# A change to a kernel

A Trainium2 kernel in raw Bass. Each change is traced through the code before it is run; then its result is given, and at the end why.

## The inputs

The reference program's inputs, by name, type and shape:

~~~text
x: float32 [128, 32, 256]
ctx_768: float32 [128, 257, 192]
L0_xattn_Wq: float32 [256, 512]
L0_xattn_Wk: float32 [192, 512]
L0_xattn_Wv: float32 [192, 512]
L0_xattn_Wo: float32 [512, 256]
L0_xattn_bo: float32 [256]
L0_attn_ln_g: float32 [256]
L0_attn_ln_b: float32 [256]
L0_attn_Wx: float32 [256, 256]
L0_attn_Ww: float32 [256, 256]
L0_attn_bw: float32 [256]
L0_attn_Wk: float32 [256, 256]
L0_attn_Wv: float32 [256, 256]
L0_attn_Wr: float32 [256, 256]
L0_attn_Wo: float32 [256, 256]
L0_ffn_U1: float32 [256, 64]
L0_ffn_V1: float32 [64, 1024]
L0_ffn_b1: float32 [1024]
L0_ffn_U2: float32 [1024, 64]
L0_ffn_V2: float32 [64, 256]
L0_ffn_b2: float32 [256]
~~~

## The kernel

This version passes the check below. Parts that the changes do not touch are left out, as marked.

~~~python
from contextlib import ExitStack
import concourse.bass as bass
import concourse.mybir as mybir
import numpy as np
F32 = mybir.dt.float32
F32R = mybir.dt.float32r
U8 = mybir.dt.uint8
ACT = mybir.ActivationFunctionType
ALU = mybir.AluOpType
AX = mybir.AxisListType
B, S, D = 128, 32, 256
L, C = 257, 192
H, DH = 8, 64
INNER = H * DH
F, R = 1024, 64
G = 8
NG = B // G
T = G * S
P = 128
LP = L + 1
LT = 2
SCALE = DH ** -0.5
EPS = 1e-5
A_MIN = 2.0 ** -25
LEVELS = 4
START = ["WV0", "WV1", "XT", "XT3", "Pf", "q0", "q1", "H0", "H1", "Y1", "Qk0", "Qk1", "q2", "H2", "H3", "Qk2", "Qk3",
         "q3", "Qk4", "Qk5", "XT2", "Qk6", "Qk7", "z"]
AFTER_SCORE = ["Qf"]
FILL1 = [["k"], ["r"], ["v"], ["Sa0", "Sa1"], ["Sa2", "Sa3"], ["Sb0", "Sb1"], ["Sb2", "Sb3"], ["O2"]]
FILL2 = [["Y3"], [], [], [], [], [], [], ["Y2"]]
GAPS = [[["f1", "i1", "f2"], ["i2"], [], ["f3"]],
# ... lines 32 to 38 left out
POOL_HATS = [([], [])] * 2 + [(["r0", "r1"], ["k0"]), (["r2", "k2"], []), (["r3", "k3"], [])] + [([], [])] * 3
HAT_ORDER = [n for before, behind in POOL_HATS for n in before + behind]
HATS = len(HAT_ORDER)
GAP_STEPS = {n for gaps in GAPS for gap in gaps for n in gap if n[0] in "fipbk"}
A_STEPS = {"XT"} | {f"q{p}" for p in range(4)} | {f"Qk{h}" for h in range(H)}
C_STEPS = {f"H{i}" for i in range(4)} | {"XT3", "Pf", "Qf", "Y3"}
BANK_ORDER = START + AFTER_SCORE + [n for b in range(G) for n in FILL1[b] + FILL2[b]]
BANKS = 4
PAIRS = {"Qk0": "Qk1", "Qk2": "Qk3", "Qk4": "Qk5", "Qk6": "Qk7", "H0": "H1", "H2": "H3",
         "Sa0": "Sa1", "Sa2": "Sa3", "Sb0": "Sb1", "Sb2": "Sb3"}
class Group:
    def __init__(self, register, plus):
        self.register, self.plus = register, plus
        self.index = register + plus
    def at(self, per_group, k):
        return self.register * per_group + (self.plus * per_group + k)
class Phase:
    def __init__(self, which, m):
        self.which, self.m = which, m
        self.a, self.b, self.c = {
            "a": (Group(0, 0), None, None), "ab": (Group(0, 1), Group(0, 0), None),
            "abc": (Group(m, 2), Group(m, 1), Group(m, 0)),
            "bc": (None, Group(0, NG - 1), Group(0, NG - 2)), "c": (None, None, Group(0, NG - 1))}[which]
    def group_of(self, name):
        return self.a if name in A_STEPS else self.c if name in C_STEPS else self.b
    def has(self, name):
        return self.group_of(name) is not None
    def before(self, count):
        total = 0
        for which in ("a", "ab", "abc", "bc"):
            if which == self.which:
                return total if which != "abc" else self.m * count(which) + total
            total += count(which) * (NG - 2 if which == "abc" else 1)
        return total
def order_of(which):
    phase = Phase(which, 0)
    return [n for n in BANK_ORDER if phase.has(n)]
def bank_of(phase, name):
    return order_of(phase.which).index(name) % BANKS
def filled(phase, name, k=1):
    bank = bank_of(phase, name)
    here = order_of(phase.which).index(name) // BANKS + k
    return phase.before(lambda which: len(order_of(which)[bank::BANKS])) + here
def y2_before(phase):
    size = {which: len(order_of(which)) for which in ("ab", "abc", "bc")}
    assert size["ab"] % BANKS == size["abc"] % BANKS
    bank = (size["bc" if phase.which == "c" else "abc"] - 1) % BANKS
    return bank, phase.before(lambda which: len(order_of(which)[bank::BANKS]))
class Chain:
    def __init__(self, engine, sem, setup, counts):
        self.engine, self.sem, self.setup, self.counts = engine, sem, setup, counts
        self.k, self.base = 0, 0
    def begin(self, phase):
        self.k = 0
        self.base = phase.before(lambda which: self.counts[which]) + self.setup
    def sign(self, instruction):
        instruction.then_inc(self.sem, 1)
        self.k += 1
        return self.k
    def need(self, k):
        self.engine.wait_ge(self.sem, self.base + k)
    def link(self, instruction):
        self.need(self.sign(instruction))
DVE_SETUP = 2
DVE_LINKS = {"a": 19, "ab": 51, "abc": 54, "bc": 35, "c": 3}
POOL_LINKS = {"a": 0, "ab": 5, "abc": 5, "bc": 5}
def build(nc, a, out):
    with ExitStack() as ctx:
        def sb(name, shape, dt=F32):
            return ctx.enter_context(nc.sbuf_tensor(name, shape, dt))
        def ps(name, shape):
            return ctx.enter_context(nc.psum_tensor(name, shape, F32))
        def sem(name):
            return ctx.enter_context(nc.semaphore(name))
# ... lines 113 to 116 left out
        w2 = sb("w2", [P, 3, 2, D])
        wz = sb("wz", [P, 2, D])
        wo2 = sb("wo2", [P, 2, D])
        u1, u2 = sb("u1", [P, 2, 2 * R]), sb("u2", [P, 8, R])
        v1, v2 = sb("v1", [P, F]), sb("v2", [P, D])
        bo, b2 = sb("bo", [P, D]), sb("b2", [P, D])
        vecs = sb("vecs", [P, 16])
        ident_r = sb("ident_r", [P, P], F32R)
        ident = ident_r[:].bitcast(F32)
        mask = sb("mask", [P, LEVELS, P], U8)
        raw_t = [sb(f"raw_t{i}", [P, 2, LP]) for i in range(2)]
        raw_n = [sb(f"raw_n{i}", [P, LT, C]) for i in range(2)]
        probs = sb("probs", [P, 2, LP])
        tailp = sb("tailp", [P, 2, P], F32R)
        pt = sb("pt", [P, LT, 256])
        ptt = sb("ptt", [P, 256], F32R)
        nmax, rsum, rinv = sb("nmax", [P, 2]), sb("rsum", [P, 2]), sb("rinv", [P, 2])
        cell, eps2 = sb("cell", [1, 1]), sb("eps2", [P, 2])
        tailc = sb("tailc", [P, 4, 256], F32R)
        xin, xb, x12 = (sb(n, [P, 2, D]) for n in ("xin", "xb", "x12"))
        xn = sb("xn", [P, 2, D])
        stats, mv = sb("stats", [P, 2, 6]), sb("mv", [P, 3, 2, 2])
        ve, rstd = sb("ve", [P, 3, 2]), sb("rstd", [P, 4, 2])
        at, vt = sb("at", [P, 2, T]), sb("vt", [P, 2, T])
        fw = sb("fw", [P, 2 * T])
        ob = vt
        s2 = sb("s2", [P, 8, P])
        pf, qf = sb("pf", [P, T]), sb("qf", [P, T])
        KB = 1024
        base = (nc.sbuf_usable_end - 88 * KB) // 32 * 32
        assert nc.sbuf_base <= base, (nc.sbuf_base, base)
        def at_(name, shape, dt, offset):
            return nc.alloc_sbuf_tensor_at(name, shape, dt, offset=base + offset)
# ... lines 150 to 164 left out
        pc = at_("pc", [P, 2, H, T], F32, 48 * KB)
        scores = ps("scores", [P, 2, 512])
        ptp = ps("ptp", [P, LT, 256])
        acc = ps("acc", [P, 2, 256])
        gb = [ps(f"gb{i}", [P, 2, 256]) for i in range(BANKS)]
        wa_in, wb_in, x_in, out_done, scratch_in = (
            sem(n) for n in ("wa_in", "wb_in", "x_in", "out_done", "scratch_in"))
        tailc_in = [sem(f"tailc_in{i}") for i in range(2)]
        ctxt_in = [sem(f"ctxt_in{i}") for i in range(2)]
        ctxn_in = [sem(f"ctxn_in{i}") for i in range(2)]
        bank_filled = [sem(f"bank_filled{i}") for i in range(BANKS)]
        bank_drained = [sem(f"bank_drained{i}") for i in range(BANKS)]
        names = ("wa_ready wz_ready wz_psum tail_split "
                 "scores_ready nmax_ready exp_ready probs_ready tailp_ready tailt_ready ptt_ready pt_ready "
                 "ptev_ready acc_ready pc_ready "
                 "xb_ready ob_ready var_ready rstd_ready xn_ready tanh_ready f_ready "
                 "inv_ready pw_ready hat_ready khat1_ready dve_chain pool_chain").split()
        s = {n: sem(n) for n in names}
        x_v = a["x"].rearrange("(g t p) d -> g p t d", g=NG, p=P)
        out_v = out.rearrange("(g t p) d -> g p t d", g=NG, p=P)
        ctxt_v, ctxn_v = a["ctx_t"], a["ctx_n"]
        scratch = nc.dram_tensor("tail_scratch", [3, B, 256], F32, kind="Internal").ap()
        wk_raw = at_("wk_raw", [P, 4, 256], F32, 24 * KB)
        wxt_raw = at_("wxt_raw", [P, 2, D], F32, 12 * KB)
        ww_raw = at_("ww_raw", [P, 2, D], F32, 14 * KB)
        tail_raw = at_("tail_raw", [P, C], F32, 44 * KB)
        tail3 = at_("tail3", [P, 3, 256], F32R, 48 * KB)
# ... lines 192 to 194 left out
        LOADS_A = [(tail_raw[:], a["ctx_tail"]), (wq[:], a["wq"]), (ident_raw[:], a["ident"]),
                   (wk_raw[:], a["wk"]), (bw_raw[:], a["bw"]), (mask_raw[:], a["mask"])]
        LOADS_B = [(bo[:], a["bo"]), (wo[:], a["wo"]), (wv_w[:], a["wv"]), (wxt_raw[:], a["wxt"]),
# ... lines 198 to 201 left out
        W_A, W_B = 16 * len(LOADS_A), 16 * len(LOADS_B)
        block = ctx.enter_context(nc.Block())
        def turns(engine, body):
            body(Phase("a", 0))
            body(Phase("ab", 0))
            with engine.Fori(0, NG - 2) as m:
                body(Phase("abc", m))
            body(Phase("bc", 0))
            body(Phase("c", 0))
        @block.sync
        def _(sp):
            for dst, src in LOADS_A:
                sp.dma_start(dst, src).then_inc(wa_in, 16)
            def body(ph):
                g = ph.a
                first = ph.which == "a"
                def load_t(b):
                    if not (first and b < 2):
                        sp.wait_ge(s["scores_ready"], g.at(2 * G, 2 * b - 2))
                    sp.dma_start(raw_t[b % 2][:], ctxt_v[g.index * G + b]).then_inc(ctxt_in[b % 2], 16)
                def load_n(b):
                    if not (first and b < 2):
                        sp.wait_ge(s["acc_ready"], g.at(G, b - 1))
                    sp.dma_start(raw_n[b % 2][:], ctxn_v[g.index * G + b]).then_inc(ctxn_in[b % 2], 16)
                def load_tails(pair):
                    if not (first and pair < 2):
                        sp.wait_ge(s["acc_ready"], g.at(G, 2 * pair - 2))
                    i = 2 * (pair % 2)
                    sp.dma_start(tailc[0:3, i:i + 2].bitcast(F32), scratch[:, bass.ds(g.index * G + 2 * pair, 2)])\
                        .then_inc(tailc_in[pair % 2], 16)
                if not first:
                    sp.wait_ge(s["xb_ready"], g.at(1, 0))
                sp.dma_start(xin[:], x_v[g.index]).then_inc(x_in, 16)
                load_t(0)
                load_t(1)
                load_n(0)
                load_n(1)
                if first:
                    sp.wait_ge(scratch_in, 16)
                load_tails(0)
                load_tails(1)
# ... lines 243 to 248 left out
            body(Phase("ab", 0))
            with sp.Fori(0, NG - 2) as m:
                body(Phase("abc", m))
        @block.tensor
        def _(pe):
            mm = nc.tensor.matmul
            def body(ph):
                ga, gp, gc = ph.a, ph.b, ph.c
                taken = []
                def wz_product():
                    pe.wait_ge(wb_in, W_B)
                    for i in range(2):
                        for j in range(2):
                            last = mm(gb[3][:, i], wxt_raw[:, j, i * P:(i + 1) * P], ww_raw[:, j], start=j == 0,
                                      stop=j == 1)
                    last.then_inc(s["wz_psum"], 1)
                if ph.which == "a":
                    pe.wait_ge(s["wa_ready"], 1)
                if ph.which == "ab":
                    pe.wait_ge(s["wz_ready"], 1)
                def tile(name):
                    bank = bank_of(ph, name)
                    taken.append(name)
                    before = filled(ph, name, 0)
                    if not (isinstance(before, int) and before == 0):
                        pe.wait_ge(bank_drained[bank], before)
                    return gb[bank]
                def done(name, last):
                    last.then_inc(bank_filled[bank_of(ph, name)], 1)
                def drained(name):
                    order = order_of(ph.which)
                    ahead = order.index(taken[-1]) - order.index(name) if taken else 0
                    if ahead > 0 and ahead % BANKS == 0:
                        return
                    pe.wait_ge(bank_drained[bank_of(ph, name)], filled(ph, name))
                def turn(name):
                    ln = 0 if name == "XT" else int(name[2]) - 1
                    x_ = xn3 if ln == 2 else xn
                    out_ = tile(name)
                    pe.wait_ge(s["xn_ready"], norms_done(ph, ln))
                    for t in range(2):
                        for c in range(2):
                            last = nc.tensor.transpose(out_[:, c, t * P:(t + 1) * P],
                                                       x_[:, t, c * P:(c + 1) * P], ident)
                    done(name, last)
                def q(p):
                    out_ = tile(f"q{p}")
                    drained("XT")
                    for c in range(2):
                        last = mm(out_[:, 0], wq[:, c, p * P:(p + 1) * P], xt1[:, c], start=c == 0, stop=c == 1)
                    done(f"q{p}", last)
                def qk_heads(p):
                    even, odd = tile(f"Qk{2 * p}"), tile(f"Qk{2 * p + 1}")
                    drained(f"q{p}")
                    for c in range(2):
                        c_ = slice(c * P, (c + 1) * P)
                        last_even = mm(even[:, c], wk[0:64, p, c_], qs[0:64, p], start=True, stop=True)
                        last_odd = mm(odd[:, c], wk[64:128, p, c_], qs[64:128, p], start=True, stop=True)
                    done(f"Qk{2 * p}", last_even)
                    done(f"Qk{2 * p + 1}", last_odd)
                def score(b):
                    pe.wait_ge(ctxt_in[b % 2], ga.at(16 * G // 2, 16 * (b // 2 + 1)))
                    if b == 0:
                        drained("Qk7")
                    if not (ph.which == "a" and b == 0):
                        pe.wait_ge(s["exp_ready"], ga.at(2 * G, 2 * b))
                    if b > 1 or b == 1 and ph.which != "a":
                        pe.wait_ge(s["ptt_ready"], ga.at(G, b - 1))
                    x = raw_t[b % 2]
                    for r in range(2):
                        mm(scores[:, r, 0:L], qk[:, 0, b, r * P:(r + 1) * P], x[:, 0, 0:L], start=True, stop=False)
                    for r in range(2):
                        half = slice(64 * r, 64 * r + 64)
                        last = mm(scores[:, r, 0:L], qk[half, 1, b, r * P:(r + 1) * P], x[half, 1, 0:L],
                                  start=False, stop=True)
                        if b == 0:
                            last.then_inc(s["scores_ready"], 1)
                    if b > 0:
                        turn_tail(b - 1, "scores_ready")
                def turn_tail(b, done_):
                    pe.wait_ge(s["tailp_ready"], ga.at(G, b + 1))
                    for r in range(2):
                        mm(scores[:, r, 384:512], tailp[:, r], ident_r[:], start=True,
                           stop=True).then_inc(s[done_], 1)
                def turn_probs(b):
                    pe.wait_ge(s["probs_ready"], ga.at(G, b + 1))
                    if not (ph.which == "a" and b == 0):
                        pe.wait_ge(s["ptev_ready"], ga.at(G, b))
                    for r in range(2):
                        for t in range(LT):
                            last = nc.tensor.transpose(ptp[:, t, r * P:(r + 1) * P],
                                                       probs[:, r, t * P:(t + 1) * P], ident)
                    last.then_inc(s["pt_ready"], 1)
                def pv(b):
                    pe.wait_ge(s["ptev_ready"], ga.at(G, b + 1))
                    pe.wait_ge(ctxn_in[b % 2], ga.at(16 * G // 2, 16 * (b // 2 + 1)))
                    if b % 2 == 0:
                        pe.wait_ge(tailc_in[b // 2 % 2], ga.at(16 * G // 4, 16 * (b // 4 + 1)))
                    if not (ph.which == "a" and b == 0):
                        pe.wait_ge(s["pc_ready"], ga.at(G, b))
                    n = raw_n[b % 2]
                    for t in range(LT):
                        mm(acc[:, 0], n[:, t, 0:P], pt[:, t], start=t == 0, stop=False)
                    pe.wait_ge(s["ptt_ready"], ga.at(G, b + 1))
                    mm(acc[:, 0], tailc[:, b % 4, 0:P], ptt[:], start=False, stop=True)
                    for t in range(LT):
                        mm(acc[64 * t:64 * t + 64, 1], n[:, t, P:C], pt[:, t], start=True, stop=False)
                    last = mm(acc[:, 1], tailc[:, b % 4, P:2 * P], ptt[:], start=False, stop=True)
                    last.then_inc(s["acc_ready"], 1)
                def wv(p):
                    out_ = tile(f"WV{p}")
                    if p == 0:
                        pe.wait_ge(s["pc_ready"], gp.at(G, G))
                    for i in range(2):
                        for c in range(2):
                            for r0 in (0, 64):
                                h = 4 * p + 2 * i + r0 // 64
                                last = mm(out_[r0:r0 + 64, i], wv_w[:, c, h], pc[:, c, h], start=c == 0,
                                          stop=c == 1)
                    done(f"WV{p}", last)
                def y1():
                    out_ = tile("Y1")
                    drained("WV1")
                    for t in range(2):
                        t_ = slice(t * P, (t + 1) * P)
                        for p in range(4):
                            last = mm(out_[:, t], o_[:, p, t_], wo[:, p], start=p == 0, stop=p == 3)
                    done("Y1", last)
                def project(name):
                    w = {"z": wz, "k": w2[:, 0], "r": w2[:, 2]}[name]
                    out_ = tile(name)
                    drained("XT2")
                    for o in range(2):
                        for c in range(2):
                            last = mm(out_[:, o], w[:, c, o * P:(o + 1) * P], xt[:, c], start=c == 0,
                                      stop=c == 1)
                    done(name, last)
                def v():
                    out_ = tile("v")
                    for t in range(2):
                        for c in range(2):
                            last = mm(out_[:, t], xt[:, c, t * P:(t + 1) * P], w2[:, 1, c], start=c == 0,
                                      stop=c == 1)
                    done("v", last)
                def s_tiles(name):
# ... lines 394 to 396 left out
                    if j == 0:
                        pe.wait_ge(s["hat_ready"], hats_done(gp, "k0", "k3")[l0 // 2])
                        if l0 == 0:
                            pe.wait_ge(s["khat1_ready"], gp.at(1, 1))
                    for c in range(2):
                        cols = slice(c * T + t * P, c * T + t * P + P)
# ... lines 403 to 420 left out
                def y2():
                    out_ = tile("Y2")
                    drained("O2")
                    for t in range(2):
                        for c in range(2):
                            last = mm(out_[:, t], o2[:, c, t * P:(t + 1) * P], wo2[:, c], start=c == 0,
                                      stop=c == 1)
                    done("Y2", last)
                def pf_():
                    out_ = tile("Pf")
                    drained("XT3")
                    for c in range(2):
                        last = mm(out_[:, 0], u1[:, c], xt3[:, c], start=c == 0, stop=c == 1)
                    done("Pf", last)
                def hidden(i):
                    even, odd = tile(f"H{i}"), tile(f"H{i + 1}")
                    drained("Pf")
                    for c in range(2):
                        f = (2 * i + 2 * c) * P
                        last_even = mm(even[:, c], v1[0:64, f:f + P], pf[0:64], start=True, stop=True)
                        last_odd = mm(odd[:, c], v1[64:128, f + P:f + 2 * P], pf[64:128], start=True, stop=True)
                    done(f"H{i}", last_even)
                    done(f"H{i + 1}", last_odd)
                def qf_():
                    out_ = tile("Qf")
                    drained("H3")
                    for c in range(8):
                        r0 = 64 * (c % 2)
                        last = mm(out_[r0:r0 + 64, 0], u2[:, c], hid[:, c], start=c < 2, stop=c > 5)
                    done("Qf", last)
                def y3():
                    out_ = tile("Y3")
                    drained("Qf")
                    for t in range(2):
                        last = mm(out_[:, t], qf[:, t * P:(t + 1) * P], v2[:], start=True, stop=True)
                    done("Y3", last)
# ... lines 457 to 480 left out
                for b in range(G):
                    if ga:
# ... lines 483 to 485 left out
                        else:
                            turn_tail(b, "tailt_ready")
                    for n in FILL1[b]:
                        if ph.has(n):
# ... lines 490 to 492 left out
                    for n in FILL2[b]:
                        if ph.has(n):
                            steps[n]()
                    if ph.which == "a" and b == 3:
                        wz_product()
            turns(pe, body)
        @block.scalar
        def _(act):
            go = nc.scalar.activation
            def body(ph):
                ga, gp, gc = ph.a, ph.b, ph.c
                def wait_tile(name):
                    bank = bank_of(ph, name)
                    act.wait_ge(bank_filled[bank], filled(ph, name))
                    return gb[bank]
                def drain(name, last):
                    last.then_inc(bank_drained[bank_of(ph, name)], 1)
                def exps(b):
                    for r in range(2):
                        act.wait_ge(s["nmax_ready"], ga.at(2 * G, 2 * b + r + 1))
                        go(probs[:, r, 0:L], scores[:, r, 0:L], ACT.Exp, bias=nmax[:, r:r + 1],
                           accum_out=rsum[:, r:r + 1]).then_inc(s["exp_ready"], 1)
                    if b > 0:
                        tail_out(b - 1)
                def tail_out(b):
                    go(ptt[0:3].rearrange("a (r q) -> a r q", r=2), scores[0:3, :, 384:512], ACT.Copy)\
                        .then_inc(s["ptt_ready"], 1)
                def pt_out(b):
                    act.wait_ge(s["pt_ready"], ga.at(G, b + 1))
                    go(pt[:], ptp[:], ACT.Copy).then_inc(s["ptev_ready"], 1)
                def pc_hi(b):
                    act.wait_ge(s["acc_ready"], ga.at(G, b + 1))
                    go(pc[:, :, :, b * S:(b + 1) * S], acc[:].rearrange("p c (h s) -> p c h s", h=H),
                       ACT.Copy).then_inc(s["pc_ready"], 1)
                def step(n):
                    if n in ("Y1", "Y2", "Y3") or n[0] == "S":
                        return
                    t = wait_tile(n)
                    if n == "XT":
                        drain(n, go(xt1[:], t[:], ACT.Copy))
                    elif n == "XT2":
                        for c in range(2):
                            last = go(xt[:, c], t[:, c], ACT.Identity, scale=vecs[:, c:c + 1],
                                      bias=vecs[:, 2 + c:3 + c])
                        drain(n, last)
                    elif n == "XT3":
                        drain(n, go(xt3[:], t[:], ACT.Copy))
                    elif n[0] == "q":
                        drain(n, go(qs[:, int(n[1])], t[:, 0], ACT.Copy))
                    elif n[:2] == "Qk":
                        h = int(n[2])
                        drain(n, go(qk[:, :, :, h * S:(h + 1) * S],
                                    t[:].rearrange("p c (b s) -> p c b s", b=G), ACT.Copy))
                    elif n[:2] == "WV":
                        drain(n, go(o_[:, 2 * int(n[2]):2 * int(n[2]) + 2], t[:], ACT.Copy))
                    elif n == "z":
                        for c in range(2):
                            last = go(at[:, c], t[:, c], ACT.Tanh, scale=0.5, bias=vecs[:, 4 + c:5 + c])
                        last.then_inc(s["tanh_ready"], 1)
                        act.wait_ge(s["tanh_ready"], gp.at(2, 1))
                        drain(n, go(at[:], at[:], ACT.Copy, scale=-0.5, bias=0.5))
                    elif n == "r":
                        go(rt_[:], t[:], ACT.Tanh, scale=0.5).then_inc(s["tanh_ready"], 1)
                        act.wait_ge(s["tanh_ready"], gp.at(2, 2))
                        drain(n, go(rt_[:], rt_[:], ACT.Copy, scale=0.5, bias=0.5))
                    elif n == "k":
                        drain(n, go(kt[:], t[:], ACT.Copy))
                    elif n == "v":
                        if gc:
                            act.wait_ge(out_done, gc.at(16, 16))
                        drain(n, go(vt[:], t[:], ACT.Copy))
                    elif n == "O2":
                        drain(n, go(o2, t[:], ACT.Copy))
                    elif n == "Pf":
                        drain(n, go(pf[:], t[:, 0], ACT.Copy))
                    elif n[0] == "H":
                        i = int(n[1])
                        for c in range(2):
                            f = 4 * (i // 2) + 2 * c + i % 2
                            last = go(hid[:, f], t[:, c], ACT.Gelu_apprx_tanh, bias=vecs[:, 6 + f:7 + f])
                        drain(n, last)
                    elif n == "Qf":
                        drain(n, go(qf[:], t[:, 0], ACT.Copy))
                for n in START:
                    if ph.has(n):
                        step(n)
                if ga:
                    exps(0)
                for n in AFTER_SCORE:
                    if ph.has(n):
                        step(n)
                for b in range(G):
                    if ga:
                        pt_out(b)
                        if b + 1 < G:
                            exps(b + 1)
                        else:
                            act.wait_ge(s["tailt_ready"], ga.at(2, 2))
                            tail_out(b)
                    for n in FILL1[b]:
                        if ph.has(n):
                            step(n)
                    if ga:
                        pc_hi(b)
                    for n in FILL2[b]:
                        if ph.has(n):
                            step(n)
                    if ph.which == "a" and b == 1:
                        act.wait_ge(wb_in, W_B)
                    if gc and b == 1:
                        act.wait_ge(bank_drained[bank_of(ph, "Y3")], filled(ph, "Y3"))
                        act.dma_start(out_v[gc.index], ob[:]).then_inc(out_done, 16)
            act.wait_ge(wa_in, W_A)
            for dst, src in LOADS_B:
                act.dma_start(dst, src).then_inc(wb_in, 16)
            act.wait_ge(s["tail_split"], 1)
            act.dma_start(scratch.rearrange("r b c -> b r c"), tail3[:].bitcast(F32)).then_inc(scratch_in, 16)
            act.wait_ge(s["wa_ready"], 1)
            turns(act, body)
            act.wait_ge(out_done, 16 * NG)
        @block.vector
        def _(dve):
            v_ = nc.vector
            chain = Chain(dve, s["dve_chain"], DVE_SETUP, DVE_LINKS)
            link, sign, need = chain.link, chain.sign, chain.need
            for buf in (tailp[:].bitcast(F32), s2[:], tail3[:].bitcast(F32), ptt[:].bitcast(F32),
# ... lines 619 to 623 left out
            link(v_.memset(fw[:], 1.0))
            dve.wait_ge(wa_in, W_A)
            link(v_.tensor_copy(tail3[:, 0, 0:C], tail_raw[:]))
            v_.tensor_copy(tail3[:, 2, 0:C], tail_raw[:])
            v_.tensor_tensor(tail3[:, 1, 0:P], tail_raw[:, 0:P], tail3[:, 0, 0:P].bitcast(F32), ALU.subtract)
            for i in (0, 2):
                last = v_.tensor_tensor(tail3[:, i, C:256], tail_raw[:, P:C], tail3[:, 0, P:C].bitcast(F32),
                                        ALU.subtract)
            last.then_inc(s["tail_split"], 1)
            v_.tensor_copy(ident_r[:], ident_raw[:])
            v_.tensor_copy(mask[:], mask_raw[:])
            v_.tensor_scalar(vecs[:, 4:6], bw_raw[:], 0.5, None, ALU.mult)
            v_.tensor_scalar(wk[:], wk_raw[:], SCALE, None, ALU.mult).then_inc(s["wa_ready"], 1)
            assert chain.k == DVE_SETUP, chain.k
            def body(ph):
# ... lines 639 to 641 left out
                def wait_tile(name):
                    bank = bank_of(ph, name)
                    dve.wait_ge(bank_filled[bank], filled(ph, name))
                    return gb[bank]
                def drain(name, last):
                    last.then_inc(bank_drained[bank_of(ph, name)], 1)
                def own_drain(name):
                    dve.wait_ge(bank_drained[bank_of(ph, name)], filled(ph, name))
                def hold(k=0):
                    if held or k:
                        need(max([k] + held))
                    held.append(sign(v_.memset(cell[:], 0.0)))
                def norm_stats(x, ln):
                    v_.bn_stats(stats[:, 0], x[:, 0])
                    hold(sign(v_.bn_stats(stats[:, 1], x[:, 1])))
                    for t in range(2):
                        last = v_.bn_aggr(mv[:, ln, t], stats[:, t])
                    link(last)
                    v_.tensor_scalar(ve[:, ln], mv[:, ln, :, 1], EPS, None, ALU.add)\
                        .then_inc(s["var_ready"], 1)
                def norm_apply(x, ln):
                    dve.wait_ge(s["rstd_ready"], norms_done(ph, ln))
                    k = 3 if ln == 1 else ln
                    xn_ = xn3 if ln == 2 else xn
                    for t in range(2):
                        last = v_.tensor_scalar(xn_[:, t], x[:, t], mv[:, ln, t, 0:1], rstd[:, k, t:t + 1],
                                                ALU.subtract, ALU.mult)
                    last.then_inc(s["xn_ready"], 1)
                def nmaxs(b):
                    for r in range(2):
                        dve.wait_ge(s["scores_ready"], ga.at(2 * G, 2 * b + r + 1))
                        v_.tensor_reduce(nmax[:, r:r + 1], scores[:, r, 0:L], AX.X, ALU.max, negate=True)\
                            .then_inc(s["nmax_ready"], 1)
                def norm_probs(b):
                    dve.wait_ge(s["exp_ready"], ga.at(2 * G, 2 * b + 2))
                    link(v_.reciprocal(rinv[:], rsum[:]))
                    for r in range(2):
                        last = v_.tensor_scalar(probs[:, r, 0:L], probs[:, r, 0:L], rinv[:, r:r + 1], None,
                                                ALU.mult)
                    last.then_inc(s["probs_ready"], 1)
                def tail_parts(b):
                    dve.wait_ge(s["probs_ready"], ga.at(G, b + 1))
                    link(v_.tensor_copy(tailp[:, :, 0:2], probs[:, :, L - 1:L].to_broadcast([P, 2, 2])))
                    v_.tensor_tensor(tailp[:, :, 2:3], probs[:, :, L - 1:L], tailp[:, :, 0:1].bitcast(F32),
                                     ALU.subtract).then_inc(s["tailp_ready"], 1)
                def decay_step(n):
                    a_flat = at[:].rearrange("p c t -> p (c t)")
                    k_flat = kt[:].rearrange("p c t -> p (c t)")
                    a4, f4, b4, p4 = (x.rearrange("p (n i) -> p n i", i=4)
                                      for x in (a_flat, fw[:], bw_[:], pw[:]))
                    def two(x, l):
                        return x.rearrange("p (m h i) -> p m h i", h=2, i=2 << l)
                    i = int(n[1]) if n[-1].isdigit() else 0
                    if n == "f1":
                        dve.wait_ge(bank_drained[bank_of(ph, "z")], filled(ph, "z"))
                        marks[n] = sign(v_.tensor_scalar(f4[:, :, 1:2], a4[:, :, 1:2], A_MIN, None, ALU.max))
                    elif n[0] == "f":
                        need(marks[f"f{i - 1}"])
                        out_ = v_.scalar_tensor_tensor(f4[:, :, i:i + 1], a4[:, :, i:i + 1], A_MIN,
                                                       f4[:, :, i - 1:i], ALU.max, ALU.mult)
                        if i == 3:
                            out_.then_inc(s["f_ready"], 1)
                        else:
                            marks[n] = sign(out_)
                    elif n[0] == "i":
                        if i == 1:
                            v_.memset(b4[:, :, 0:1], 1.0)
                        if i == 3:
                            dve.wait_ge(s["f_ready"], gp.at(1, 1))
                        else:
                            need(marks[f"f{i}"])
                        out_ = v_.reciprocal(b4[:, :, i:i + 1], f4[:, :, i:i + 1])
                        if i == 3:
                            out_.then_inc(s["inv_ready"], 1)
                    elif n == "pw":
                        dve.wait_ge(s["f_ready"], gp.at(1, 1))
                        v_.scalar_tensor_tensor(p4, a4[:, :, 0:1].to_broadcast([P, T // 2, 4]), A_MIN, f4,
                                                ALU.max, ALU.mult).then_inc(s["pw_ready"], 1)
                    elif n == "bw":
                        dve.wait_ge(s["inv_ready"], gp.at(1, 1))
                        dve.wait_ge(s["pw_ready"], gp.at(LEVELS - 1, 1))
                        marks[n] = sign(v_.tensor_tensor(a4, b4, f4[:, :, 3:4].to_broadcast([P, T // 2, 4]),
                                                         ALU.mult))
                    elif n == "k1":
                        dve.wait_ge(bank_drained[bank_of(ph, "k")], filled(ph, "k"))
                        need(marks["bw"])
                        v_.tensor_tensor(khat[:, 1], k_flat, a_flat, ALU.mult).then_inc(s["khat1_ready"], 1)
                    elif n[0] == "b":
                        if i == 1:
                            dve.wait_ge(s["khat1_ready"], gp.at(1, 1))
                        else:
                            dve.wait_ge(s["hat_ready"], hats_done(gp, "k2")[0])
                        b_, p_ = two(a_flat, i), two(pw[:], i)
                        marks[n] = sign(v_.tensor_tensor(
                            b_[:, :, 0], b_[:, :, 0],
                            p_[:, :, 1, (2 << i) - 1:2 << i].to_broadcast([P, 2 * T // (4 << i), 2 << i]),
                            ALU.mult))
                    else:
                        dve.wait_ge(s["hat_ready"], hats_done(gp, f"r{i}")[0])
                        need(marks[f"b{i}"])
                        p_ = two(pw[:], i)
                        v_.tensor_tensor(p_[:, :, 1], p_[:, :, 1],
                                         p_[:, :, 0, (2 << i) - 1:2 << i].to_broadcast(
                                             [P, 2 * T // (4 << i), 2 << i]),
                                         ALU.mult).then_inc(s["pw_ready"], 1)
                def step(n):
                    if n == "Y1":
                        dve.wait_ge(s["xb_ready"], gp.at(1, 1))
                        if gc:
                            dve.wait_ge(s["ob_ready"], gc.at(1, 1))
                        drain(n, v_.tensor_tensor(x12[:], wait_tile(n)[:], xb[:], ALU.add))
                    elif n[0] == "S":
                        j, l0 = int(n[2]), 0 if n[1] == "a" else 2
                        t = wait_tile(n)
                        if l0:
                            own_drain(f"Sa{j}")
                        first = 4 * (j // 2) + j % 2
                        k = 0
                        for l in range(2):
                            hold(k)
                            i = v_.copy_predicated(
                                s2[:, first:first + 3:2],
                                mask[:, l0 + l:l0 + l + 1].to_broadcast([P, 2, P]), t[:, :, l * P:(l + 1) * P])
                            if l == 0:
                                k = sign(i)
                        drain(n, i)
                    elif n == "Y2":
                        bank, count = y2_before(ph)
                        dve.wait_ge(bank_filled[bank], count)
                        v_.tensor_tensor(x12[:], gb[bank][:], x12[:], ALU.add).then_inc(bank_drained[bank], 1)
                        dve.wait_ge(bank_drained[bank], count)
                        norm_stats(x12, 2)
                    elif n == "Y3":
                        t = wait_tile(n)
                        dve.wait_ge(s["ob_ready"], gc.at(1, 1))
                        drain(n, v_.tensor_tensor(ob[:], t[:], ob[:], ALU.add))
                    elif n in GAP_STEPS:
                        decay_step(n)
                def gap(b, i):
                    for n in GAPS[b][i]:
                        if gc if n == "Y3" else gp:
                            step(n)
                if ga:
                    dve.wait_ge(x_in, ga.at(16, 16))
                    norm_stats(xin, 0)
                if gc:
                    step("Y2")
                for n in START:
                    if n == "WV0" and ga:
                        norm_apply(xin, 0)
                    if n == "WV1" and gc:
                        norm_apply(x12, 2)
                    if n == "Qk1" and gp:
                        own_drain("Y1")
                        norm_stats(x12, 1)
                    if n == "q3" and gp:
                        norm_apply(x12, 1)
                    if ph.has(n):
                        step(n)
                if ga:
                    nmaxs(0)
                    norm_probs(0)
                    tail_parts(0)
                for b in range(G):
                    gap(b, 0)
                    if ga:
                        if b + 1 < G:
                            nmaxs(b + 1)
                    gap(b, 1)
                    if ga and b + 1 < G:
                        norm_probs(b + 1)
                        tail_parts(b + 1)
                    gap(b, 2)
                    gap(b, 3)
                    if ph.which == "a" and b == 4:
                        dve.wait_ge(s["wz_psum"], 1)
                        v_.tensor_copy(wz[:], gb[3][:]).then_inc(s["wz_ready"], 1)
                if ph.which != "c":
                    assert chain.k == DVE_LINKS[ph.which], chain.k
            turns(dve, body)
        @block.gpsimd
        def _(pool):
            p_ = nc.gpsimd
            chain = Chain(pool, s["pool_chain"], 0, POOL_LINKS)
            def body(ph):
                ga, gp, gc = ph.a, ph.b, ph.c
                chain.begin(ph)
                link = chain.link
                half = vecs[:, 14:16]
                def rstds(ln):
                    pool.wait_ge(s["var_ready"], norms_done(ph, ln))
                    i = p_.tensor_tensor(rstd[:, ln], ve[:, ln], half, ALU.pow)
                    if ln == 1:
                        link(i)
                        link(p_.tensor_tensor(rstd[:, 3], mv[:, 1, :, 1], rstd[:, 1], ALU.mult))
                        link(p_.tensor_tensor(rstd[:, 3], rstd[:, 3], rstd[:, 1], ALU.mult))
                        link(p_.tensor_tensor(rstd[:, 3], rstd[:, 3], eps2[:], ALU.add))
                        link(p_.tensor_tensor(rstd[:, 3], rstd[:, 3], half, ALU.pow))
                        i = p_.tensor_tensor(rstd[:, 3], rstd[:, 3], rstd[:, 1], ALU.mult)
                    i.then_inc(s["rstd_ready"], 1)
                def hat(n):
                    l = int(n[1])
                    if n[0] == "r":
                        if l == 0:
                            pool.wait_ge(bank_drained[bank_of(ph, "r")], filled(ph, "r"))
                            pool.wait_ge(s["f_ready"], gp.at(1, 1))
                        else:
                            pool.wait_ge(s["pw_ready"], gp.at(LEVELS - 1, l))
                        i = p_.tensor_tensor(rhat[:, l], rt_[:].rearrange("p c t -> p (c t)"),
                                             (pw if l else fw)[:], ALU.mult)
                    else:
                        if l == 0:
                            pool.wait_ge(bank_drained[bank_of(ph, "k")], filled(ph, "k"))
                            pool.wait_ge(s["inv_ready"], gp.at(1, 1))
                        if l == 3:
                            pool.wait_ge(bank_filled[bank_of(ph, "v")], filled(ph, "v"))
                        i = p_.tensor_tensor(khat[:, l], kt[:].rearrange("p c t -> p (c t)"),
                                             at[:].rearrange("p c t -> p (c t)") if l else bw_[:], ALU.mult)
                    i.then_inc(s["hat_ready"], 1)
                if ga:
                    rstds(0)
                if gc:
                    rstds(2)
                    p_.tensor_tensor(ob[:], x12[:], b2[:].rearrange("p (o d) -> p o d", o=1).to_broadcast([P, 2, D]),
                                     ALU.add).then_inc(s["ob_ready"], 1)
                if gp:
                    rstds(1)
                if ga:
                    pool.wait_ge(s["xn_ready"], norms_done(ph, 0))
                    if ph.which == "a":
                        pool.wait_ge(wb_in, W_B)
                    p_.tensor_tensor(xb[:], xin[:], bo[:].rearrange("p (o d) -> p o d", o=1).to_broadcast([P, 2, D]),
                                     ALU.add).then_inc(s["xb_ready"], 1)
                for b in range(G):
                    if gp:
                        for n in POOL_HATS[b][0]:
                            hat(n)
                    if gp:
                        for n in POOL_HATS[b][1]:
                            hat(n)
                if ph.which != "c":
                    assert chain.k == POOL_LINKS[ph.which], chain.k
            pool.wait_ge(s["wa_ready"], 1)
            turns(pool, body)
def hats_done(group, *names):
    return [group.at(HATS, HAT_ORDER.index(n) + 1) for n in names]
def norms_done(phase, ln):
    here = [l for l, group in ((0, phase.a), (2, phase.c), (1, phase.b)) if group]
    return phase.before({"a": 1, "ab": 2, "abc": 3, "bc": 2}.get) + here.index(ln) + 1
def level_masks():
    t = np.arange(P)
    key, query = t[:, None], t[None, :]
    masks = [(key // 4 == query // 4) & (key <= query)]
    for n in (4, 8, 16):
        masks.append((key // (2 * n) == query // (2 * n)) & (key // n < query // n))
    return np.stack(masks, 1).astype(np.float32)
def chunks(w, p=P):
    return np.ascontiguousarray(w.reshape(-1, p, w.shape[-1]).transpose(1, 0, 2))
def kernel(x, ctx_768, L0_xattn_Wq, L0_xattn_Wk, L0_xattn_Wv, L0_xattn_Wo, L0_xattn_bo, L0_attn_ln_g,
# ... lines 901 to 917 left out
    def column(v):
        return np.ascontiguousarray(np.asarray(v).reshape(-1, P).T)
    def rows(v):
        return np.ascontiguousarray(np.broadcast_to(np.asarray(v), (P, D)))
# ... lines 922 to 935 left out
    a = {n: nc.dram_tensor(f"in_{n}", v.shape, mybir.dt.from_np(v.dtype), kind="ExternalInput").ap()
         for n, v in arrays.items()}
    out = nc.dram_tensor("out", (B * S, D), F32, kind="ExternalOutput").ap()
# ... lines 939 to 942 left out
~~~

## The check

Each version is built for the chip and then run in the instruction-level simulator with its race detector on. The run must end, and the outputs must be finite and agree with the reference within bounds. A version can fail by a data race, a semaphore race, a deadlock, NaN or inf, wrong values, a read of memory that it has not written, or a refusal by the build. The simulator fills memory that was never written with NaN and refuses most reads of bytes that still belong to an earlier tile. The race detector takes semaphore waits and drains, with what follows from them, as order. Queue order serves between TensorE's matmuls and transposes, except in the row-tile case below; on another engine it does not order a compute instruction's write after an earlier compute instruction's read, whatever the distance. It also counts as data races, when nothing orders them, two engines on one PSUM bank and 32-partition quadrant, reads included; two matmuls from different row tiles of one tiling mode into one bank and quadrant; and two Pool instructions in which different Q7 cores both read or both write the same 16 partitions, the cores being counted from each operand's start partition. A wait on an engine's compute instruction covers its earlier compute instructions. Most reads of SBUF or PSUM bytes last written under another tensor's name are refused, padding included.

## Change 1, to the kernel above

~~~diff
--- before.py
+++ after.py
@@ -126,9 +126,10 @@
         mask = sb("mask", [P, LEVELS, P], U8)
         raw_t = [sb(f"raw_t{i}", [P, 2, LP]) for i in range(2)]
         raw_n = [sb(f"raw_n{i}", [P, LT, C]) for i in range(2)]
+        nat = [sb(f"nat{i}", [P, LT, 384], F32R) for i in range(2)]
         probs = sb("probs", [P, 2, LP])
         tailp = sb("tailp", [P, 2, P], F32R)
-        pt = sb("pt", [P, LT, 256])
+        pth, ptl = sb("pth", [P, LT, 256], F32R), sb("ptl", [P, LT, 256], F32R)
         ptt = sb("ptt", [P, 256], F32R)
         nmax, rsum, rinv = sb("nmax", [P, 2]), sb("rsum", [P, 2]), sb("rinv", [P, 2])
         cell, eps2 = sb("cell", [1, 1]), sb("eps2", [P, 2])
@@ -174,9 +175,9 @@
         ctxn_in = [sem(f"ctxn_in{i}") for i in range(2)]
         bank_filled = [sem(f"bank_filled{i}") for i in range(BANKS)]
         bank_drained = [sem(f"bank_drained{i}") for i in range(BANKS)]
-        names = ("wa_ready wz_ready wz_psum tail_split "
+        names = ("wa_ready wz_ready wz_psum tail_split nhi_ready nlo_ready "
                  "scores_ready nmax_ready exp_ready probs_ready tailp_ready tailt_ready ptt_ready pt_ready "
-                 "ptev_ready acc_ready pc_ready "
+                 "pth_ready ptl_ready acc_ready pc_ready "
                  "xb_ready ob_ready var_ready rstd_ready xn_ready tanh_ready f_ready "
                  "inv_ready pw_ready hat_ready khat1_ready dve_chain pool_chain").split()
         s = {n: sem(n) for n in names}
@@ -221,7 +222,7 @@
                     sp.dma_start(raw_t[b % 2][:], ctxt_v[g.index * G + b]).then_inc(ctxt_in[b % 2], 16)
                 def load_n(b):
                     if not (first and b < 2):
-                        sp.wait_ge(s["acc_ready"], g.at(G, b - 1))
+                        sp.wait_ge(s["nlo_ready"], g.at(G, b - 1))
                     sp.dma_start(raw_n[b % 2][:], ctxn_v[g.index * G + b]).then_inc(ctxn_in[b % 2], 16)
                 def load_tails(pair):
                     if not (first and pair < 2):
@@ -333,27 +334,28 @@
                 def turn_probs(b):
                     pe.wait_ge(s["probs_ready"], ga.at(G, b + 1))
                     if not (ph.which == "a" and b == 0):
-                        pe.wait_ge(s["ptev_ready"], ga.at(G, b))
+                        pe.wait_ge(s["ptl_ready"], ga.at(G, b))
                     for r in range(2):
                         for t in range(LT):
                             last = nc.tensor.transpose(ptp[:, t, r * P:(r + 1) * P],
                                                        probs[:, r, t * P:(t + 1) * P], ident)
                     last.then_inc(s["pt_ready"], 1)
                 def pv(b):
-                    pe.wait_ge(s["ptev_ready"], ga.at(G, b + 1))
-                    pe.wait_ge(ctxn_in[b % 2], ga.at(16 * G // 2, 16 * (b // 2 + 1)))
+                    pe.wait_ge(s["ptl_ready"], ga.at(G, b + 1))
+                    pe.wait_ge(s["nlo_ready"], ga.at(G, b + 1))
                     if b % 2 == 0:
                         pe.wait_ge(tailc_in[b // 2 % 2], ga.at(16 * G // 4, 16 * (b // 4 + 1)))
                     if not (ph.which == "a" and b == 0):
                         pe.wait_ge(s["pc_ready"], ga.at(G, b))
-                    n = raw_n[b % 2]
-                    for t in range(LT):
-                        mm(acc[:, 0], n[:, t, 0:P], pt[:, t], start=t == 0, stop=False)
-                    pe.wait_ge(s["ptt_ready"], ga.at(G, b + 1))
-                    mm(acc[:, 0], tailc[:, b % 4, 0:P], ptt[:], start=False, stop=True)
-                    for t in range(LT):
-                        mm(acc[64 * t:64 * t + 64, 1], n[:, t, P:C], pt[:, t], start=True, stop=False)
-                    last = mm(acc[:, 1], tailc[:, b % 4, P:2 * P], ptt[:], start=False, stop=True)
+                    n = nat[b % 2]
+                    terms = [(0, n[:, t, lo:lo + P], p_[:, t]) for t in range(LT)
+                             for lo, p_ in ((0, pth), (0, ptl), (256, pth))]
+                    terms += [(1, n[:, t, P:2 * P], p_[:, t]) for t in range(LT) for p_ in (pth, ptl)]
+                    terms += [(i, tailc[:, b % 4, i * P:(i + 1) * P], ptt[:]) for i in range(2)]
+                    for k, (i, w, x) in enumerate(terms):
+                        if k == len(terms) - 2:
+                            pe.wait_ge(s["ptt_ready"], ga.at(G, b + 1))
+                        last = mm(acc[:, i], w, x, start=k == 0, stop=k == len(terms) - 1)
                     last.then_inc(s["acc_ready"], 1)
                 def wv(p):
                     out_ = tile(f"WV{p}")
@@ -507,6 +509,11 @@
                     return gb[bank]
                 def drain(name, last):
                     last.then_inc(bank_drained[bank_of(ph, name)], 1)
+                def n_hi(b):
+                    act.wait_ge(ctxn_in[b % 2], ga.at(16 * G // 2, 16 * (b // 2 + 1)))
+                    if not (ph.which == "a" and b < 2):
+                        act.wait_ge(s["acc_ready"], ga.at(G, b - 1))
+                    go(nat[b % 2][:, :, 0:C], raw_n[b % 2][:], ACT.Copy).then_inc(s["nhi_ready"], 1)
                 def exps(b):
                     for r in range(2):
                         act.wait_ge(s["nmax_ready"], ga.at(2 * G, 2 * b + r + 1))
@@ -517,9 +524,9 @@
                 def tail_out(b):
                     go(ptt[0:3].rearrange("a (r q) -> a r q", r=2), scores[0:3, :, 384:512], ACT.Copy)\
                         .then_inc(s["ptt_ready"], 1)
-                def pt_out(b):
+                def pt_hi(b):
                     act.wait_ge(s["pt_ready"], ga.at(G, b + 1))
-                    go(pt[:], ptp[:], ACT.Copy).then_inc(s["ptev_ready"], 1)
+                    go(pth[:], ptp[:], ACT.Copy).then_inc(s["pth_ready"], 1)
                 def pc_hi(b):
                     act.wait_ge(s["acc_ready"], ga.at(G, b + 1))
                     go(pc[:, :, :, b * S:(b + 1) * S], acc[:].rearrange("p c (h s) -> p c h s", h=H),
@@ -576,6 +583,8 @@
                 for n in START:
                     if ph.has(n):
                         step(n)
+                    if n == "XT3" and ga:
+                        n_hi(0)
                 if ga:
                     exps(0)
                 for n in AFTER_SCORE:
@@ -583,11 +592,12 @@
                         step(n)
                 for b in range(G):
                     if ga:
-                        pt_out(b)
+                        pt_hi(b)
                         if b + 1 < G:
+                            n_hi(b + 1)
                             exps(b + 1)
                         else:
-                            act.wait_ge(s["tailt_ready"], ga.at(2, 2))
+                            act.wait_ge(s["tailt_ready"], ga.at(1, 1))
                             tail_out(b)
                     for n in FILL1[b]:
                         if ph.has(n):
@@ -684,6 +694,10 @@
                     link(v_.tensor_copy(tailp[:, :, 0:2], probs[:, :, L - 1:L].to_broadcast([P, 2, 2])))
                     v_.tensor_tensor(tailp[:, :, 2:3], probs[:, :, L - 1:L], tailp[:, :, 0:1].bitcast(F32),
                                      ALU.subtract).then_inc(s["tailp_ready"], 1)
+                def pt_lo(b):
+                    dve.wait_ge(s["pth_ready"], ga.at(G, b + 1))
+                    v_.tensor_tensor(ptl[:], ptp[:], pth[:].bitcast(F32), ALU.subtract)\
+                        .then_inc(s["ptl_ready"], 1)
                 def decay_step(n):
                     a_flat = at[:].rearrange("p c t -> p (c t)")
                     k_flat = kt[:].rearrange("p c t -> p (c t)")
@@ -805,6 +819,7 @@
                 for b in range(G):
                     gap(b, 0)
                     if ga:
+                        pt_lo(b)
                         if b + 1 < G:
                             nmaxs(b + 1)
                     gap(b, 1)
@@ -828,6 +843,14 @@
                 chain.begin(ph)
                 link = chain.link
                 half = vecs[:, 14:16]
+                def n_lo(b):
+                    pool.wait_ge(s["nhi_ready"], ga.at(G, b + 1))
+                    i = b % 2
+                    p_.tensor_tensor(nat[i][:, :, 256:384], raw_n[i][:, :, 0:P],
+                                     nat[i][:, :, 0:P].bitcast(F32), ALU.subtract)
+                    p_.tensor_tensor(nat[i][:, :, C:256], raw_n[i][:, :, P:C],
+                                     nat[i][:, :, P:C].bitcast(F32), ALU.subtract)\
+                        .then_inc(s["nlo_ready"], 1)
                 def rstds(ln):
                     pool.wait_ge(s["var_ready"], norms_done(ph, ln))
                     i = p_.tensor_tensor(rstd[:, ln], ve[:, ln], half, ALU.pow)
@@ -867,6 +890,7 @@
                 if gp:
                     rstds(1)
                 if ga:
+                    n_lo(0)
                     pool.wait_ge(s["xn_ready"], norms_done(ph, 0))
                     if ph.which == "a":
                         pool.wait_ge(wb_in, W_B)
@@ -876,6 +900,9 @@
                     if gp:
                         for n in POOL_HATS[b][0]:
                             hat(n)
+                    if ga:
+                        if b + 1 < G:
+                            n_lo(b + 1)
                     if gp:
                         for n in POOL_HATS[b][1]:
                             hat(n)
~~~

### Trace

1. The hunks, in order.
 - Allocations: `nat[0..1]` [P,2,384] F32R added; `pt` becomes `pth` and `ptl`, F32R.
 - Semaphores: `nhi_ready`, `nlo_ready`, `pth_ready`, `ptl_ready` in; `ptev_ready` out.
 - `load_n`: waits on `nlo_ready` instead of `acc_ready`.
 - `turn_probs`: waits on `ptl_ready`. `pv`: new operands, flags and waits; bank `acc`.
 - ACT: `n_hi` added (after "XT3", and for b+1 in the loop); `pt_out` becomes `pt_hi`.
 - ACT: the wait on `tailt_ready` goes from `ga.at(2, 2)` to `ga.at(1, 1)`; PSUM tensor `scores`.
 - DVE: `pt_lo` added. Pool: `n_lo` added, for 0 and for b+1.

2. Space. `nat` adds 2 * 2 * 384 * 4 = 6144 bytes per partition, and the split of `pt` adds 2048, so 8 KiB. The full total cannot be formed, since lines 113 to 116 are left out. The printed `sb` tensors come to roughly 60 KiB before the change, below an area of 88 KiB at the top of about 208 KiB. Nothing printed shows an overflow.

3. Are all `nat` columns written before `pv` reads them? `n_hi` writes columns 0:192. `n_lo` writes 256:384 from raw columns 0:128, and 192:256 from raw 128:192. Every column 0:384 is covered. The reads are 0:128, 256:384 and 128:256. `pv(b)` waits on `nlo_ready` at b+1, and Pool reached that only after `nhi_ready` b+1, which follows the DMA wait in `n_hi`. The 16-multiples on `ctxn_in[b % 2]` are those that `pv` used before. No unwritten read here.

4. Reuse of `raw_n` and `nat`. `load_n(2)` waits on `nlo_ready` >= 1: `n_lo(0)` done, which itself waited for `n_hi(0)`, so both readers of `raw_n[0]` are finished. In group 1, `load_n(0)` waits for 7, which is `n_lo(6)` of group 0, again slot 0. `n_hi(2)` waits on `acc_ready` >= 1, which is `pv(0)`, the last reader of `nat[0]`. The two `n_lo` instructions write disjoint columns and start at partition 0, so each core keeps its own partitions; the increment on the second covers the first. SBUF only, so Pool is legal. `nlo_ready` orders both reuses.

5. Flags in `pv`. `acc` is [P,2,256] fp32, exactly one 2 KiB bank. Terms: six for i=0, four for i=1, two tail terms, so 12. Only k=0 has `start`. Does the first i=1 matmul then add to old data? The Trainium skill's PSUM page says a `first_mm` clears the written bits of the whole bank over the quadrants written, and a later matmul without it overwrites where the bit is clear. Output 0 covers all 128 partitions, so i=1 columns are overwritten first and then accumulated. For i=1, raw columns 128:192 go hi into partitions 0 to 63 and lo into 64 to 127. The old code left t=0 and t=1 partial sums in those two halves, and the tail split stores hi and lo in the same two halves, so the later product must sum both halves. The `ptt_ready` wait at k=10 precedes both tail terms. Arithmetic holds: hi*hi, hi*lo and lo*hi for the main columns.

6. `pth` and `ptl`. `pt_hi(b)` follows `pt_ready`; `pt_lo(b)` follows `pth_ready`, so ACT and DVE do not meet on the `ptp` bank. `turn_probs(b)` waits for the previous `ptl_ready`, hence for both readers of `ptp`. `pt_hi(b+1)` overwrites `pth`, which `pv(b)` reads: `pt_ready` for b+1 comes from `turn_probs(b+1)`, after `pv(b)` if the partly omitted PE loop keeps that order; those lines are left out. `pt_lo` has one PSUM input and one SBUF input, legal on VectorE.

7. Could the new waits deadlock? `n_hi(b+1)` needs `acc_ready` b, which is `pv(b-1)`, an earlier PE step. `pt_lo(b)` needs `pt_hi(b)`, which ACT does before `exps(b+1)`, so `nmaxs(b+1)` is not needed first. `n_lo(3)` sits behind hats r0 and r1, whose inputs come from DVE gaps; most of GAPS is left out, so no cycle can be shown. `n_hi(0)` needs only a DMA and an earlier group's `pv`.

8. The wait `act.wait_ge(s["tailt_ready"], ga.at(1, 1))`. How many increments does a group bring? `turn_tail` is untouched:
 `for r in range(2): mm(scores[:, r, 384:512], tailp[:, r], ident_r[:], start=True, stop=True).then_inc(s[done_], 1)`.
 The `.then_inc` is inside the loop. At b=7 PE calls `turn_tail(b, "tailt_ready")`, which gives two increments: r=0 takes it to 1, r=1 to 2. Per group the totals are 2, 4, ..., 2(g+1).
 ACT's new threshold in group g is g+1. Group 0: 1, met by the r=0 matmul alone. Group 1: 2, already met by group 0. Group 2: 3 against 4 already there. Last ga group 15: 16 against 30 already there.

9. What does ACT then read? `tail_out(7)` reads `scores[0:3, :, 384:512]`, both r. `scores` is [P,2,512] fp32, 2 KiB per r, so r=1 is its own bank. In group 0 the r=1 matmul writes columns 384:512 of that bank while ACT may read partitions 0 to 2 of it: the same bytes, and the same bank and quadrant. The PSUM page also warns that two engines together on one bank and quadrant raise a collision.

10. Does another wait order them? Before `tail_out(7)` ACT waits in `pt_hi(7)` on `pt_ready`, from `turn_probs(7)`. Where that stands among the left-out lines 483 to 485 is not printed, but `turn_tail` is the `else` branch at the end of that `ga` block, so it follows them. Only a `turn_probs` issued after it could cover it, and the next visible lines are the FILL1 loop; a `turn_probs` hidden at 490 to 492 would be after FILL1. That is unlikely, since `pv(7)` needs its result. `n_hi` is not called at b=7. The `acc_ready` wait comes in `pc_hi(7)`, after `tail_out`. `nmax_ready` and `exp_ready` concern earlier matmuls. So the r=1 write and ACT's read are unordered in group 0, and from group 1 both r are.

11. Could it be a semaphore race instead? Both increments come from PE in order, and value 1 belongs to the r=0 matmul only. The wait has one meaning; it is simply too small. Stale tail values would also give wrong numbers, but the unordered pair exists on any schedule and comes first, at b=7 of phase "a".

12. Weighing: the new operand paths close, with the PE and GAPS omissions unresolved. The halved count on `tailt_ready`, against a producer that still increments twice, leaves ACT's copy of `scores` unordered with the matmul into its second bank. The forecast is a data race on PSUM `scores`.

Verdict before the run: it fails with a data race (chance of passing: 4 in 100).

### Result

The version failed with a data race.

~~~text
PsumBankConflict: PSUM bank conflict (core 0): Activation READ(scores) and the earlier PE WRITE(scores) both use PSUM bank 1, partitions 0-31, and nothing orders them: the earlier instruction is PE instruction #196 and engine Activation is only synchronized with PE instructions through #195.
Prior Instruction I-639 :  PE Matmult out=[dt.float32@scores_set+896:[[1024, 128], [1, 128]]] in=[dt.float32r@ident_r_set:[[128, 128], [1, 128]], dt.float32r@tailp_set+128:[[256, 128], [1, 128]]] start_tensor_calc=True stop_tensor_calc=True tile_size=(128, 128) tile_position=(0, 0)  update:S[tailt_ready]++1
Current Instruction I-2003 : ACT Activation wait:S[tailt_ready]>=1 out=[dt.float32r@ptt_set:[[256, 3], [1, 256]]] in=[dt.float32@scores_set+384:[[1024, 3], [512, 2], [1, 128]], 0, 1, 0] func=ActivationFunctionType.Copy  update:S[ptt_ready]++1
~~~

## Trying a fix

Steps 8 to 10 found it. `scores_set+896` is 512 + 384, the r=1 write of I-639, PE #196. I-2003 waits for `tailt_ready` >= 1, which covers only #195. The repair must count both increments per group, so `ga.at(2, 2)`; no other printed wait names `tailt_ready`.

~~~diff
--- before.py
+++ after.py
@@ -598,5 +598,5 @@
                             exps(b + 1)
                         else:
-                            act.wait_ge(s["tailt_ready"], ga.at(1, 1))
+                            act.wait_ge(s["tailt_ready"], ga.at(2, 2))
                             tail_out(b)
                     for n in FILL1[b]:
~~~

In group g the wait becomes 2g + 2, exactly the total after both matmuls of that group's `turn_tail(7)`, so neither bank is read early and the count is always reachable. The patch adds no space. The remaining risk is a fault hidden behind the first: `n_lo(3)` behind hats r0 and r1, or `pth` reuse, both resting on left-out lines. The printed waits for `nat`, `raw_n` and `ptp` close, so a pass is likely. Chance of passing: 94 in 100.

The patched version passed the check.

The run confirms that the count of two per group removes the race and that no second fault was hidden behind it in the simulator; the patched version was not run on a chip. The patch cures the fault: ACT now waits for both matmuls before `tail_out(7)`. It adds no more order than needed and gives up only the changed threshold. The new operand paths stay.

## Why change 1 failed

The deciding rule comes from the code: a wait must reach the count of the last increment that guards the bytes read, in every group, unless another wait already orders the write of those bytes. Before the change the threshold was 2g + 2, the full count after group g, and this alone kept the last tail copy behind both transposing matmuls.

The Trainium skill's PSUM page adds that a TensorE write and a ScalarE read on one bank and quadrant at once raise a collision and mostly return wrong data. A chip would thus be exposed to that collision or a stale tail.

The trace in hindsight. The forecast before the first run was right. Step 8 decided it, and steps 9 and 10 carried it to the second bank of `scores` and to the absence of another wait. One remark beside the fault is wrong: step 4 closes by saying that `nlo_ready` orders both reuses, but it orders only that of `raw_n`; the reuse of `nat` is ordered by `acc_ready`, as the same step says earlier. Step 10 partly rested on left-out lines for the place of `turn_probs(7)`; the message closes that, since it finds nothing that orders the pair. The doubts left open in step 2 (space), step 6 (`pth` overwritten while `pv` reads it) and step 7 (a cycle through the Pool hats) are settled for the build and simulator by the patched version, which passed with only this wait changed.

To carry over. When a change alters the group multiplier or offset in a semaphore wait, count the increments its producer makes per group, loops included, and check that the threshold reaches the count after the last write that the consumer reads, unless another wait already orders that write, and that the producer can reach it without first waiting for this consumer, in the first group and in later ones.
